# Rescheduling of the Q products, output projections, expert mixes and K/weight loads over the attention loop's slots

A Trainium2 kernel in raw Bass, reviewed for correctness before it was run.

## The reference

~~~python
import numpy as np
import jax
import jax.numpy as jnp
def _softmax(x, axis=-1):
    return jax.nn.softmax(x, axis=axis)
def _gelu(x):
    return jax.nn.gelu(x, approximate=True)
def _silu(x):
    return jax.nn.silu(x)
def _sigmoid(x):
    return jax.nn.sigmoid(x)
def _layernorm(x, axis=-1, eps=1e-05):
    m = jnp.mean(x, axis=axis, keepdims=True)
    v = jnp.var(x, axis=axis, keepdims=True)
    return (x - m) / jnp.sqrt(v + eps)
def _scatter_add(tgt, idx, src, axis=0):
    return tgt.at[idx].add(src)
def _segment_sum(src, seg, n):
    return jax.ops.segment_sum(src, seg, n)
kernel_name = 'mk_flamingo_gated_d2_seqx_r4_84d505'
def setup_inputs(seed: int=0):
    np.random.seed(seed)
    _w = jnp.asarray
    def _rec_inputs():
        import jax
        import jax.numpy as jnp
        _rk = jax.random.key(seed)
        x = -0.000125 + 0.9999 * jax.random.normal(jax.random.fold_in(_rk, 1), (2, 512, 1024), jnp.float32)
        _lenS = 512 - jax.random.randint(jax.random.fold_in(_rk, 7), (2,), 0, max(1, 512 // 4) + 1, jnp.int32)
        _lenS2 = 1024 - jax.random.randint(jax.random.fold_in(_rk, 8), (2,), 0, max(1, 1024 // 4) + 1, jnp.int32)
        _ctx_4096P = jax.random.normal(jax.random.fold_in(_rk, 11), (2, 16, 1024), jnp.float32)
        _ctx_4096c = jax.random.dirichlet(jax.random.fold_in(_rk, 511), 0.3 * jnp.ones((16,), jnp.float32), (2, 1024))
        _ctx_4096t = jnp.einsum('bsk,bkd->bsd', _ctx_4096c, _ctx_4096P)
        _ctx_4096t = _ctx_4096t * jax.lax.rsqrt(jnp.mean(jnp.square(_ctx_4096t)) + 1e-12) * 0.953939
        ctx_4096 = -5.72187e-05 + 0.999849 * (_ctx_4096t + 0.3 * jax.random.normal(jax.random.fold_in(_rk, 611), (2, 1024, 1024), jnp.float32))
        _g = jax.random.normal(jax.random.fold_in(_rk, 9001), (2, 2), jnp.float32)
        _g = jnp.sign(_g) * jnp.maximum(jnp.abs(_g), 1.0) + (_g == 0) * 1.0
        g_xattn = _g[0]
        g_ffn = _g[1]
        return (x, ctx_4096, g_xattn, g_ffn)
    x, ctx_4096, g_xattn, g_ffn = _rec_inputs()
    def _L0_xattn_setup():
        import jax, jax.numpy as jnp
        import numpy as np
        QMIN = 0.0
        QMAX = 255.0
        def fake_quant(x, scale, zp):
            s = scale.reshape(())
            z = zp.reshape(())
            q = jnp.clip(jnp.round(x / s + z), QMIN, QMAX)
            return (q - z) * s
        key = jax.random.key(seed)
        k1, k2 = jax.random.split(key)
        B, M, K, N = (4, 512, 1024, 1024)
        x1 = jax.random.normal(k1, (B, M, K), dtype=jnp.float32)
        x2 = jax.random.normal(k2, (B, K, N), dtype=jnp.float32)
        x1_scale = jnp.full((1,), 8.0 / 255.0, dtype=jnp.float32)
        x1_zp = jnp.full((1,), 128.0, dtype=jnp.float32)
        x2_scale = jnp.full((1,), 8.0 / 255.0, dtype=jnp.float32)
        x2_zp = jnp.full((1,), 128.0, dtype=jnp.float32)
        return {'x1': x1, 'x2': x2, 'x1_scale': x1_scale, 'x1_zp': x1_zp, 'x2_scale': x2_scale, 'x2_zp': x2_zp}
    _L0_xattn_all = _L0_xattn_setup()
    _L0_xattn_in = {k: v for k, v in _L0_xattn_all.items() if k in ('x1_scale', 'x1_zp', 'x2_scale', 'x2_zp')}
    del _L0_xattn_all
    def _L0_ffn_setup():
        import math
        import jax, jax.numpy as jnp
        import numpy as np
        SCALING = 16.0 / 32.0
        def real_fourier_orthogonal_multiply(c):
            n = c.shape[-1]
            sqrt_n = math.sqrt(n)
            pair_scale = math.sqrt(n / 2.0)
            max_f = (n - 1) // 2
            work = c.astype(jnp.float32)
            dc = (work[..., 0] * sqrt_n)[..., None].astype(jnp.complex64)
            cos = work[..., 1:1 + 2 * max_f:2] * pair_scale
            sin = work[..., 2:2 + 2 * max_f:2] * pair_scale
            mid = (cos - 1j * sin).astype(jnp.complex64)
            parts = [dc, mid]
            if n % 2 == 0:
                parts.append((work[..., -1] * sqrt_n)[..., None].astype(jnp.complex64))
            spectrum = jnp.concatenate(parts, axis=-1)
            return jnp.fft.irfft(spectrum, n=n, axis=-1).astype(c.dtype)
        key = jax.random.key(seed)
        ks = jax.random.split(key, 9)
        B, S, D_in, D_out, R0, R1, E = (4, 512, 1024, 1024, 32, 8, 3)
        x = jax.random.normal(ks[0], (B, S, D_in), dtype=jnp.float32)
        W_base = jax.random.normal(ks[1], (D_out, D_in), dtype=jnp.float32) * 0.02
        b_base = jax.random.normal(ks[2], (D_out,), dtype=jnp.float32) * 0.02
        enc0 = jax.random.normal(ks[3], (R0, D_in), dtype=jnp.float32) * 0.02
        enc1 = jax.random.normal(ks[4], (R1, D_in), dtype=jnp.float32) * 0.02
        coefs0 = jax.random.normal(ks[5], (E, D_out, R0), dtype=jnp.float32) * 0.02
        coefs1 = jax.random.normal(ks[6], (E, D_out, R1), dtype=jnp.float32) * 0.02
        mask0 = jax.random.randint(ks[7], (E, D_out, R0), 0, 2).astype(bool)
        mask1 = jax.random.randint(ks[8], (E, D_out, R1), 0, 2).astype(bool)
        return dict(x=x, W_base=W_base, b_base=b_base, enc0=enc0, enc1=enc1, coefs0=coefs0, coefs1=coefs1, mask0=mask0, mask1=mask1)
    _L0_ffn_all = _L0_ffn_setup()
    _L0_ffn_in = {k: v for k, v in _L0_ffn_all.items() if k in ('W_base', 'b_base', 'enc0', 'enc1', 'coefs0', 'coefs1', 'mask0', 'mask1')}
    del _L0_ffn_all
    def _L1_xattn_setup():
        import jax, jax.numpy as jnp
        import numpy as np
        B, Q, D = (8, 64, 1024)
        CTX = 1024
        H, KV, HD = (16, 4, 96)
        G = H // KV
        key = jax.random.key(seed)
        ks = jax.random.split(key, 6)
        s = 0.02
        return {'latents': jax.random.normal(ks[0], (B, Q, D), jnp.float32), 'context': jax.random.normal(ks[1], (B, CTX, D), jnp.float32), 'Wq': jax.random.normal(ks[2], (H * HD, D), jnp.float32) * s, 'Wk': jax.random.normal(ks[3], (KV * HD, D), jnp.float32) * s, 'Wv': jax.random.normal(ks[4], (KV * HD, D), jnp.float32) * s, 'Wo': jax.random.normal(ks[5], (D, H * HD), jnp.float32) * s}
    _L1_xattn_all = _L1_xattn_setup()
    _L1_xattn_in = {k: v for k, v in _L1_xattn_all.items() if k in ('Wq', 'Wk', 'Wv', 'Wo')}
    del _L1_xattn_all
    def _L1_ffn_setup():
        import jax, jax.numpy as jnp
        import numpy as np
        K_TOP = 8
        key = jax.random.key(seed)
        k1, k2, k3 = jax.random.split(key, 3)
        B, S, H, E = (4, 1024, 1024, 64)
        hidden_states = jax.random.normal(k1, (B, S, H), dtype=jnp.float32)
        router_weight = jax.random.normal(k2, (E, H), dtype=jnp.float32)
        router_bias = jnp.zeros((E,), dtype=jnp.float32)
        expert_bias = jax.random.normal(k3, (E, H), dtype=jnp.float32) * 0.1
        return {'hidden_states': hidden_states, 'router_weight': router_weight, 'router_bias': router_bias, 'expert_bias': expert_bias}
    _L1_ffn_all = _L1_ffn_setup()
    _L1_ffn_in = {k: v for k, v in _L1_ffn_all.items() if k in ('router_weight', 'router_bias', 'expert_bias')}
    del _L1_ffn_all
    return {'x': x, 'ctx_4096': ctx_4096, 'g_xattn': g_xattn, 'g_ffn': g_ffn, 'L0_xattn_x1_scale': _L0_xattn_in['x1_scale'], 'L0_xattn_x1_zp': _L0_xattn_in['x1_zp'], 'L0_xattn_x2_scale': _L0_xattn_in['x2_scale'], 'L0_xattn_x2_zp': _L0_xattn_in['x2_zp'], 'L0_ffn_W_base': _L0_ffn_in['W_base'], 'L0_ffn_b_base': _L0_ffn_in['b_base'], 'L0_ffn_enc0': _L0_ffn_in['enc0'], 'L0_ffn_enc1': _L0_ffn_in['enc1'], 'L0_ffn_coefs0': _L0_ffn_in['coefs0'], 'L0_ffn_coefs1': _L0_ffn_in['coefs1'], 'L0_ffn_mask0': _L0_ffn_in['mask0'], 'L0_ffn_mask1': _L0_ffn_in['mask1'], 'L1_xattn_Wq': _L1_xattn_in['Wq'], 'L1_xattn_Wk': _L1_xattn_in['Wk'], 'L1_xattn_Wv': _L1_xattn_in['Wv'], 'L1_xattn_Wo': _L1_xattn_in['Wo'], 'L1_ffn_router_weight': _L1_ffn_in['router_weight'], 'L1_ffn_router_bias': _L1_ffn_in['router_bias'], 'L1_ffn_expert_bias': _L1_ffn_in['expert_bias']}
def reference(x, ctx_4096, g_xattn, g_ffn, L0_xattn_x1_scale, L0_xattn_x1_zp, L0_xattn_x2_scale, L0_xattn_x2_zp, L0_ffn_W_base, L0_ffn_b_base, L0_ffn_enc0, L0_ffn_enc1, L0_ffn_coefs0, L0_ffn_coefs1, L0_ffn_mask0, L0_ffn_mask1, L1_xattn_Wq, L1_xattn_Wk, L1_xattn_Wv, L1_xattn_Wo, L1_ffn_router_weight, L1_ffn_router_bias, L1_ffn_expert_bias):
    import jax
    import jax.numpy as jnp
    def _L0_xattn_ref(x1, x2, x1_scale, x1_zp, x2_scale, x2_zp):
        import jax, jax.numpy as jnp
        import numpy as np
        QMIN = 0.0
        QMAX = 255.0
        def fake_quant(x, scale, zp):
            s = scale.reshape(())
            z = zp.reshape(())
            q = jnp.clip(jnp.round(x / s + z), QMIN, QMAX)
            return (q - z) * s
        q1 = fake_quant(x1, x1_scale, x1_zp)
        q2 = fake_quant(x2, x2_scale, x2_zp)
        return jnp.matmul(q1, q2)
    def _L0_ffn_ref(x, W_base, b_base, enc0, enc1, coefs0, coefs1, mask0, mask1):
        import math
        import jax, jax.numpy as jnp
        import numpy as np
        SCALING = 16.0 / 32.0
        def real_fourier_orthogonal_multiply(c):
            n = c.shape[-1]
            sqrt_n = math.sqrt(n)
            pair_scale = math.sqrt(n / 2.0)
            max_f = (n - 1) // 2
            work = c.astype(jnp.float32)
            dc = (work[..., 0] * sqrt_n)[..., None].astype(jnp.complex64)
            cos = work[..., 1:1 + 2 * max_f:2] * pair_scale
            sin = work[..., 2:2 + 2 * max_f:2] * pair_scale
            mid = (cos - 1j * sin).astype(jnp.complex64)
            parts = [dc, mid]
            if n % 2 == 0:
                parts.append((work[..., -1] * sqrt_n)[..., None].astype(jnp.complex64))
            spectrum = jnp.concatenate(parts, axis=-1)
            return jnp.fft.irfft(spectrum, n=n, axis=-1).astype(c.dtype)
        base = jnp.einsum('bsd,od->bso', x, W_base) + b_base
        e0 = jnp.einsum('bsd,rd->bsr', x, enc0)
        e1 = jnp.einsum('bsd,rd->bsr', x, enc1)
        w0 = coefs0 * mask0.astype(coefs0.dtype)
        w1 = coefs1 * mask1.astype(coefs1.dtype)
        decoded = jnp.einsum('bsr,eor->ebso', e0, w0) + jnp.einsum('bsr,eor->ebso', e1, w1)
        transformed = real_fourier_orthogonal_multiply(decoded)
        update = transformed.sum(axis=0)
        return base + update * SCALING
    def _L1_xattn_ref(latents, context, Wq, Wk, Wv, Wo):
        import jax, jax.numpy as jnp
        import numpy as np
        B, Q, D = (8, 64, 1024)
        CTX = 1024
        H, KV, HD = (16, 4, 96)
        G = H // KV
        b, q_len, _ = latents.shape
        hidden = jnp.concatenate([context, latents], axis=1)
        s_len = hidden.shape[1]
        q = (latents @ Wq.T).reshape(b, q_len, H, HD)
        k = (hidden @ Wk.T).reshape(b, s_len, KV, HD)
        v = (hidden @ Wv.T).reshape(b, s_len, KV, HD)
        q = q.transpose(0, 2, 1, 3).reshape(b, KV, G, q_len, HD)
        k = k.transpose(0, 2, 1, 3)
        v = v.transpose(0, 2, 1, 3)
        scale = 1.0 / jnp.sqrt(jnp.asarray(HD, q.dtype))
        scores = jnp.einsum('bkgqd,bksd->bkgqs', q, k) * scale
        attn = jax.nn.softmax(scores.astype(jnp.float32), axis=-1).astype(q.dtype)
        out = jnp.einsum('bkgqs,bksd->bkgqd', attn, v)
        out = out.reshape(b, H, q_len, HD).transpose(0, 2, 1, 3).reshape(b, q_len, H * HD)
        return out @ Wo.T
    def _L1_ffn_ref(hidden_states, router_weight, router_bias, expert_bias):
        import jax, jax.numpy as jnp
        import numpy as np
        K_TOP = 8
        B, S, H = hidden_states.shape
        E = router_weight.shape[0]
        T = B * S
        flat = hidden_states.reshape(T, H)
        logits = jnp.einsum('th,eh->te', flat, router_weight) + router_bias
        scores = jax.nn.softmax(logits, axis=-1)
        topk_w, topk_idx = jax.lax.top_k(scores, K_TOP)
        w_sum = topk_w.sum(axis=-1, keepdims=True)
        w_dense = jnp.zeros((T, E), dtype=scores.dtype).at[jnp.arange(T)[:, None], topk_idx].add(topk_w)
        bias_mix = jnp.einsum('te,eh->th', w_dense, expert_bias)
        out = flat * w_sum + bias_mix
        return out.reshape(B, S, H)
    x = x + jnp.tanh(g_xattn[0]) * _L0_xattn_ref(_layernorm(x, axis=-1), ctx_4096, L0_xattn_x1_scale, L0_xattn_x1_zp, L0_xattn_x2_scale, L0_xattn_x2_zp)
    x = x + jnp.tanh(g_ffn[0]) * _L0_ffn_ref(_layernorm(x, axis=-1), L0_ffn_W_base, L0_ffn_b_base, L0_ffn_enc0, L0_ffn_enc1, L0_ffn_coefs0, L0_ffn_coefs1, L0_ffn_mask0, L0_ffn_mask1)
    x = x + jnp.tanh(g_xattn[1]) * _L1_xattn_ref(_layernorm(x, axis=-1), ctx_4096, L1_xattn_Wq, L1_xattn_Wk, L1_xattn_Wv, L1_xattn_Wo)
    x = x + jnp.tanh(g_ffn[1]) * _L1_ffn_ref(_layernorm(x, axis=-1), L1_ffn_router_weight, L1_ffn_router_bias, L1_ffn_expert_bias)
    return x
_drawn_inputs = setup_inputs
def setup_inputs(seed=0):
    import zlib
    import numpy as np
    out = dict(_drawn_inputs(seed))
    spreads = {'g_ffn': (-1.0, 0.6), 'L1_ffn_router_bias': (0.0, 0.8)}
    factors = {'L0_ffn_b_base': 8.0,
     'L0_ffn_enc0': 8.0,
     'L0_ffn_enc1': 8.0,
     'L0_ffn_coefs0': 8.0,
     'L0_ffn_coefs1': 8.0,
     'L1_xattn_Wq': 8.0,
     'L1_xattn_Wk': 8.0,
     'L1_xattn_Wv': 7.404,
     'L1_xattn_Wo': 7.137,
     'L1_ffn_router_weight': 8.0,
     'L1_ffn_expert_bias': 8.0}
    for name, (base, spread) in spreads.items():
        noise = np.random.default_rng([zlib.crc32(name.encode()), seed]).standard_normal(out[name].shape)
        drawn = base * np.exp(spread * noise) if base else spread * noise
        out[name] = jnp.asarray(drawn.astype(out[name].dtype))
    for name, factor in factors.items():
        out[name] = (out[name] * factor).astype(out[name].dtype)
    return out
~~~

## The kernel before

This version passed the check below.

Parts that the change does not touch are left out, as marked.

~~~python
from contextlib import ExitStack
import concourse.bass as bass
from concourse import mybir
from concourse.alu_op_type import AluOpType as ALU
ACT = mybir.ActivationFunctionType
F32 = mybir.dt.float32
F16 = mybir.dt.float16
U8 = mybir.dt.uint8
I32 = mybir.dt.int32
AX = mybir.AxisListType.X
P = 128
D = 1024
NC = D // P
B, QL, CTX = 2, 512, 1024
NT = B * QL // P
TPB = QL // P
SL = CTX + QL
NS = SL // P
KV, G, HD = 4, 4, 96
KVD = KV * HD
QG = G * HD
NJ = QG // P
VW = 2 * HD
HP = 32
E, R = 3, 40
R2, RK = 64, 104
NE, TOP = 64, 8
EPS = 1e-5
MAGIC = 1.5 * 2.0 ** 23
MID = 128.0
QMAX = 255.0
WS = 64.0
SCALE = 1.0 / float(HD) ** 0.5
RING = 4
LAG = 3
NSB = SL // 512
TS = B * KV
UPS = TPB * G
NU = TS * UPS
PT = 4
HSLAB = 2 * NC * P
HI, LO = 0, 1
def flamingo(nc, x_d, ctx_d, ctx_t_d, par_d, ident_d, wk_d, wv_d, wq_d, wo_d, wb_d, bb_d, ft_d,
             coef_d, mask_d, enc_d, rw_d, rb_d, eb_d, out_d):
    with ExitStack() as ctx:
        def sb(name, shape, dt):
            return ctx.enter_context(nc.sbuf_tensor(name, shape, dt))
        def sem(name):
            return ctx.enter_context(nc.semaphore(name))
# ... lines 50 to 60 left out
        def view(region, start, n, dt=F16):
            per = 2 if (dt == F32 and region.dtype == F16) else 1
            v = region[:, start:start + n * per]
            return v.bitcast(F32) if per == 2 else v
        wk = view(region_w, 0, 2 * NC * KVD).rearrange("p (h c n) -> p h c n", h=2, c=NC)
        wv = view(region_w, 2 * NC * KVD, 2 * NC * KVD).rearrange("p (h c n) -> p h c n", h=2, c=NC)
# ... lines 67 to 145 left out
        ps = ctx.enter_context(nc.psum_tensor("ps", [P, 8, 512], F32))
        S1, Z1, S2, Z2 = 4, 5, 6, 7
        RS1, RS2, ALPHA, CC, CR, CK, TGW, D1, D2, TMP = range(10)
        k_dram = nc.dram_tensor("k_scratch", (B, 2, KVD, SL), F16).ap()
        v_dram = nc.dram_tensor("v_scratch", (B, KV, P, NS, VW), F16).ap()
# ... lines 151 to 155 left out
        wsum_step, wsum_hi, wsum_ok = sem("wsum_step"), sem("wsum_hi"), sem("wsum_ok")
        w_hi, w_split = sem("w_hi"), sem("w_split")
        c_hi, c_split = sem("c_hi"), sem("c_split")
        n_aff, n_clip, n_done = sem("n_aff"), sem("n_clip"), sem("n_done")
# ... lines 160 to 176 left out
        cast_hi, cast_lo = sem("cast_hi"), sem("cast_lo")
        turned = [sem(f"turned{r}") for r in range(4)]
        ff_ready, ff_ok = sem("ff_ready"), sem("ff_ok")
        k_ld = [sem(f"k_ld{b}") for b in range(B)]
        v_ld = [sem(f"v_ld{b}") for b in range(B)]
        q_ready, q_hi, q_free, q_set, q_dup = (
            sem(n) for n in ("q_ready", "q_hi", "q_free", "q_set", "q_dup"))
        sc_ready, max_ok, e32_ok, exp_ok, plo_ok, pv_ok = (
            sem(n) for n in ("sc_ready", "max_ok", "e32_ok", "exp_ok", "plo_ok", "pv_ok"))
        q_ld = [sem(f"q_ld{b}") for b in range(B)]
        pt_hi_ld = [sem(f"pt_hi_ld{r}") for r in range(PT)]
        pt_lo_ld = [sem(f"pt_lo_ld{r}") for r in range(PT)]
        inv_ok, part_ok, o_ok = sem("inv_ok"), sem("part_ok"), sem("o_ok")
        o_hi_ok, o_lo_ok, wo_ready, wo_free = (sem(n) for n in ("o_hi_ok", "o_lo_ok", "wo_ready", "wo_free"))
        o_ld = [sem(f"o_ld{r}") for r in range(2)]
        y4_ok, y4_hi, y4_lo = sem("y4_ok"), sem("y4_hi"), sem("y4_lo")
        k4_st, v4_st = sem("k4_st"), sem("v4_st")
        lt_ready, lt_hi, lt_lo = sem("lt_ready"), sem("lt_hi"), sem("lt_lo")
        y7_ok, t7_ready, t7_hi, t7_lo = sem("y7_ok"), sem("t7_ready"), sem("t7_hi"), sem("t7_lo")
        turned4 = [sem(f"turned4_{r}") for r in range(2)]
        lg_ready, lg_step, lg_ok, ex_ok = (sem(n) for n in ("lg_ready", "lg_step", "lg_ok", "ex_ok"))
        top_ok, rest_step, x6_ok = sem("top_ok"), sem("rest_step"), sem("x6_ok")
        top_step, wt_ok, wx_ready, wx_ok, xs_ok, mix_ready, fin_ok = (
            sem(n) for n in ("top_step", "wt_ok", "wx_ready", "wx_ok", "xs_ok", "mix_ready", "fin_ok"))
        out_st = sem("out_st")
        def cols(t, start, n):
            return t[:, bass.ds(start, n)]
        def x_tile(i, start=0, n=D):
            return cols(x_res, i * D + start, n)
        def slab(i, h):
            return cols(ln_t, i * HSLAB + h * NC * P, NC * P)
        def batch_slabs(b):
            return cols(ln_t, b * TPB * HSLAB, TPB * HSLAB).rearrange(
                "p (t h c k) -> p t h c k", t=TPB, h=2, c=NC)
        def bank(i, n=512, m=P):
            return ps[0:m, i, 0:n]
        def wide(i, dt=F32):
            if dt == F16:
                return ps[:, i, :].bitcast(F16)
            return ps[:, i:i + 2, :].rearrange("p b n -> p (b n)")
        def split_passes(a, b):
            return ((a(HI), b(HI)), (a(HI), b(LO)), (a(LO), b(HI)))
        CY_B, CY_F, CY_WB, CY_WQ0, CY_E, CY_G = 0, 8, 10, 12, 13, 14
        W_WQ0, W_E, W_G = 2 * RING, 3 * RING, 4 * RING
        EB_CUTS = (0, 384, 704, D)
        TOP_STEPS = 4
        LN1, LN2, LN3, LN4 = 0, NT, 2 * NT, 3 * NT
        N_Y2, N_Y3 = (0, 1, 2, 3, 4, 6, 8, 10), (5, 7, 9, 11, 12, 13, 14, 15)
        def landed(n):
            return 32 * (n // 4 + 1)
        Q_AT = {4: (0, 0), 5: (0, 1), 8: (1, 0), 9: (1, 1), 10: (2, 0), 11: (2, 1)}
        Q_AT_FIRST = {2: (0, 0), 3: (0, 1), 5: (1, 0), 7: (1, 1), 9: (2, 0), 11: (2, 1)}
        V_AT = {0: 2, 1: 3}
        WO_AT = {2: 4, 3: 5, 6: 6, 7: 7, 12: 0, 13: 1, 14: 2, 15: 3}
        WO_AT_LAST = {1: 4, 2: 5, 5: 6, 6: 7, 9: 0, 10: 1, 13: 2, 14: 3}
        WO_SPLIT, WQ_SPLIT = {7: 0, 8: 1, 9: 2, 10: 3}, {12: 0, 13: 1, 14: 2, 15: 3}
        WQ_LOAD, WO_LOAD = {8: 0, 9: 1, 10: 2, 11: 3}, {3: 0, 4: 1, 5: 2, 6: 3}
        KV_LOAD = {1: 0, 2: 1, 7: 2, 12: 3, 13: 4}
        LAST = NU - UPS
        STATS4 = {-2: 0, 0: 1, 3: 2, 7: 3, 11: 4, 15: 5}
        NORM4 = {-1: 0, 1: 1, 4: 2, 8: 3, 12: 4}
        LOW4 = {0: 0, 2: 1, 5: 2, 9: 3, 13: 4}
        ROUTE = {2: 0, 4: 1, 7: 2, 11: 3, 15: 4}
        CHOOSE = {3: 0, 5: 1, 8: 2, 12: 3}
        CHOOSE_REST = {4: 0, 6: 1, 9: 2, 13: 3}
        TURN_W = {5: 0, 8: 1, 10: 2, 14: 3}
        SCALE_X = {5: 0, 8: 1, 10: 2, 14: 3}
        MIX = {7: (0, 0), 8: (0, 1), 11: (1, 0), 12: (1, 1), 15: (2, 0)}
        STORE = {9: 0, 13: 1}
        def wo_n(g):
            return W_G + 2 * RING * g
        def wq_n(g):
            return W_G + 2 * RING * (g - 1) + RING if g else W_WQ0
        def q_at(m):
            t, u = m // UPS, m % UPS
            return (Q_AT_FIRST if t == 0 else Q_AT if t < TS - 1 else {}).get(u)
        def q_rows(j):
            own, last = slice(0, HD), slice(j * 32, (j + 1) * 32)
            return ((j, own, own), (G - 1, last, slice(HD, P)))
        def q_end(m):
            return q_at(m)[0] if q_at(m) and q_at(m)[1] != 0 else None
        def q_done(t):
            return max(u for u, (j, part) in (Q_AT_FIRST if t == 0 else Q_AT).items() if j == NJ - 1)
        def wo_at(m):
            t, u = m // UPS, m % UPS
            w = (WO_AT if t < TS - 1 else WO_AT_LAST).get(u)
            if w is None or (w >= 4 and t == 0):
                return None
            return 8 * (t - 1 if w >= 4 else t) + w
        def o_at(m):
            return (m - 7) // 4 if m >= 7 and m % 4 == 3 else None
        def use(m, r):
            return 16 * (m // r + 1)
        block = ctx.enter_context(nc.Block())
        @block.sync
        def _(sp):
            def ring(s, dst, src, used=None, count=0):
                if used is not None:
                    sp.wait_ge(used, count)
                sp.dma_start(dst, src).then_inc(ld[s], 16)
            def pair(s, n):
                return stage[:, s, 0:2 * n].rearrange("p (c n) -> p c n", c=2)
            def load_ctx_t(t, used=None, count=0, pieces=range(RING)):
                b, half = t // 2, t % 2
                src = ctx_t_d[b].rearrange("(c p) s -> p c s", p=P)
                for s in pieces:
                    ring(s, pair(s, QL), src[:, 2 * s:2 * s + 2, half * QL:(half + 1) * QL], used, count + s)
            def load_ctx(b, n):
                used, count = (n_done, NC * b + n - RING + 1) if n >= RING else (c_split, RING * (2 * b + 1) + n + 1)
                ring(n % RING, stage[:, n % RING, :], ctx_d[b, n * P:(n + 1) * P, :], used, count)
            def load_x(i):
                sp.dma_start(x_tile(i), x_d[i * P:(i + 1) * P, :]).then_inc(x_ld, 16)
            def store_keys(t, b, s0):
                sp.wait_ge(k_lo_ok, NJ * (t + 1))
                for h in (HI, LO):
                    dst = k_dram[b, h].rearrange("(j p) s -> p j s", p=P)[:, :, s0:s0 + QL]
                    sp.dma_start(dst, k_out[:, :, h, :]).then_inc(k_stored, 16)
            def store_values(t, b, s0):
# ... lines 295 to 366 left out
            for n in range(NC):
                used, count = (f_used, RING + n + 1) if n < RING else (we_ok, n - RING + 1)
                ring(n % RING, stage[:, n % RING, :], wb_d[n * P:(n + 1) * P, :], used, count)
            sp.wait_ge(xc_ok, NT)
            sp.dma_start(bias_rows, bb_d).then_inc(bb_ld, 16)
            def load_wq(g, s):
                sp.wait_ge(w_split, wo_n(g - 1) + s + 1 if g else 0)
                ring(s, pair(s, QG), wq_d[g * P:(g + 1) * P, 2 * s:2 * s + 2, :])
            def load_wo(g, s):
                sp.wait_ge(w_split, wq_n(g) + s + 1 if g else W_E + s + 1)
                dst = stage[:, s, 0:NJ * 256].rearrange("p (j n) -> p j n", j=NJ)
                ring(s, dst, wo_d[g * P:(g + 1) * P, :, s * 256:(s + 1) * 256])
            def load_k(t, piece):
# ... lines 380 to 383 left out
                elif piece == 1:
                    src = k_dram[b, HI, g * HD:g * HD + 2 * HP, :].rearrange("(n d) s -> d n s", n=2)
                    sp.dma_start(k_head[HD:P, b, :, :], src).then_inc(k_ld[b], 16)
                else:
                    r = piece - 2
                    src = k_dram[b, HI, g * HD + 2 * HP:(g + 1) * HD, r * 512:(r + 1) * 512]
# ... lines 390 to 403 left out
            for n in range(4, 2 * NT):
                turn(n, N_Y2.index(n) if n in N_Y2 else N_Y3.index(n))
            store_k(0)
            sp.wait_ge(k4_st, 32)
# ... lines 408 to 417 left out
            load_v(0)
            ring(0, stage[:, 0, 0:NC * NE], rw_d, w_split, W_WQ0 + 1)
            for s in range(1, RING):
                c0, c1 = EB_CUTS[s - 1:s + 1]
                ring(s, stage[:, s, 0:c1 - c0], eb_d[:, c0:c1], w_split, W_WQ0 + s + 1)
            sp.wait_ge(v_lo_ok, 5 * 4 + 2)
            sp.dma_start(v_dram[1].rearrange("k p s w -> p k s w")[:, :, CTX // P:CTX // P + 2, :], v_out[:, :, 0:2, :]
                         ).then_inc(v4_st, 16)
            sp.wait_ge(k4_st, 64)
            sp.wait_ge(v4_st, 32)
            def spread_low_q(t, n):
                b = t % B
                sp.wait_ge(q_free, 2 * NJ * (t + 1))
                sp.dma_start(q_head[HD:P, b, 0:NJ, n, :], q_rest[b][n * HP:(n + 1) * HP, 0:NJ, :]).then_inc(q_ld[b], 16)
            def copy_last_q(t):
                b = t % B
                sp.wait_ge(q_ld[b], 64 * ((t + t % 2) // 2) - 32)
                for n in range(2):
                    sp.dma_start(q_rest[b][n * HP:(n + 1) * HP, :, :], q_rest[b][2 * HP:HD, :, :]).then_inc(q_ld[b], 16)
            def turn_o(k):
                if k >= 2:
                    sp.wait_ge(wo_ready, 2 * k - 2)
                sp.wait_ge(o_lo_ok, k + 1)
                sp.dma_start_transpose(o_t[:, k % 2, :, :, :].rearrange("p h j q -> p (h j) q"),
                                       o_cast[:, :, :].rearrange("p h n -> p (h n)")).then_inc(o_ld[k % 2], 16)
            def turn4(i):
                sp.wait_ge(y4_lo, i + 1)
                sp.dma_start_transpose(cols(ln_t, i * HSLAB, HSLAB).rearrange("p (c k) -> p c k", c=2 * NC),
                                       y4_cast[:, i % 2, :, :].rearrange("p h d -> p (h d)")).then_inc(turned4[i % 2], 16)
            def store(i):
                sp.wait_ge(fin_ok, 2 * i + 2)
                sp.dma_start(out_d[i * P:(i + 1) * P, :], x_tile(i)).then_inc(out_st, 16)
            for m in range(NU):
                t, u = m // UPS, m % UPS
                if o_at(m) is not None and m < NU - 1:
                    turn_o(o_at(m))
                if m - LAST in LOW4:
                    turn4(LOW4[m - LAST])
                if m >= PT:
                    sp.wait_ge(pv_ok, m - PT + 1)
                sp.wait_ge(exp_ok, m + 1)
                sp.dma_start_transpose(pt_hi[:, m % PT, :, :], p_hi[:, m % 2, :]).then_inc(pt_hi_ld[m % PT], 16)
                if t < TS - 1 and u == q_done(t) + 1:
                    spread_low_q(t + 1, 1)
                if t < TS - 1 and u == q_done(t) + 2:
                    copy_last_q(t + 1)
                sp.wait_ge(plo_ok, m + 1)
                sp.dma_start_transpose(pt_lo[:, m % PT, :, :], p_lo[:, m % 2, :]).then_inc(pt_lo_ld[m % PT], 16)
                if m == 1:
                    sp.wait_ge(v_lo_ok, 6 * 4)
                    sp.dma_start(v_dram[1].rearrange("k p s w -> p k s w")[:, :, CTX // P + 2:NS, :], v_last[:, :, :, :]
                                 ).then_inc(v4_st, 16)
                if t < TS - 1 and u == q_done(t):
                    spread_low_q(t + 1, 0)
                piece = KV_LOAD.get(u)
                if piece is not None and t < TS - 1:
                    if piece == 0 and t > 0:
                        sp.wait_ge(pv_ok, UPS * t)
                    if piece < 3:
                        load_k(t + 1, piece)
                    elif piece == 3:
                        load_k(t + 1, 3)
                        load_k(t + 1, 4)
                    else:
                        if t == 0:
                            sp.wait_ge(v4_st, 48)
                        load_v(t + 1)
                if t % 2 == 0 and u in WQ_LOAD and t < TS - 2:
                    load_wq(t // 2 + 1, WQ_LOAD[u])
                if t == 0 and u in WO_LOAD:
                    load_wo(0, WO_LOAD[u])
                if t % 2 == 1 and u in WO_LOAD and t < TS - 1:
                    load_wo(t // 2 + 1, WO_LOAD[u])
                if m - LAST in STORE:
                    store(STORE[m - LAST])
            turn4(5)
            store(2)
            turn4(6)
            for i in range(3, NT - 1):
                store(i)
            for half in range(2):
                hs = slice(half * 512, (half + 1) * 512)
                sp.wait_ge(fin_ok, 2 * NT - 1 + half)
                sp.dma_start(out_d[(NT - 1) * P:NT * P, hs], x_tile(NT - 1, half * 512, 512)).then_inc(out_st, 16)
            sp.wait_ge(out_st, 16 * (NT + 1))
        @block.tensor
        def _(pe):
            def passes(out, pairs, first, last):
                for n, (a, b) in enumerate(pairs):
                    ins = nc.tensor.matmul(out, a, b, start=first and n == 0, stop=last and n == len(pairs) - 1)
                return ins
            def by_tile(out):
                return out.rearrange("p (t k) -> p t k", t=TPB)
            def project_k(t, chunk_wait, x_of, shape=lambda out: out):
                if t > 0:
                    pe.wait_ge(k_lo_ok, NJ * t)
                for c in range(NC):
                    chunk_wait(c)
                    for j in range(NJ):
                        ins = passes(shape(bank(j)), split_passes(lambda h: wk[:, h, c, j * P:(j + 1) * P],
                                                                  lambda h: x_of(c, h)), c == 0, c == NC - 1)
                        if c == NC - 1:
                            ins.then_inc(k_ready, 1)
            def key_terms(chunks, hw, hx, first=False, last=False):
                for c in chunks:
                    for j in range(NJ):
                        ins = nc.tensor.matmul(bank(j), wk[:, hw, c, j * P:(j + 1) * P], ctx_t[:, 0, c, hx, :],
                                               start=first, stop=last and c == chunks[-1])
                        if last and c == chunks[-1]:
                            ins.then_inc(k_ready, 1)
            def first_keys():
# ... lines 529 to 535 left out
                for s in range(RING):
                    chunks = (1,) if s == 0 else (2 * s, 2 * s + 1)
                    pe.wait_ge(c_hi, s + 1)
                    pe.wait_ge(w_hi, s + 1)
                    key_terms(chunks, HI, HI)
                    pe.wait_ge(w_split, s + 1)
                    key_terms(chunks, LO, HI)
                    pe.wait_ge(c_split, s + 1)
# ... lines 544 to 564 left out
            def values_landed(c):
                if c % 2 == 0:
                    pe.wait_ge(w_split, RING + c // 2 + 1)
            def fourier(chunks):
                for c in chunks:
# ... lines 570 to 581 left out
            for t in range(4):
                half = t % 2
                if t == 0:
                    first_keys()
                else:
                    project_k(t, keys_landed(t), lambda c, h: ctx_t[:, half, c, h, :])
                for tt in range(TPB):
# ... lines 589 to 592 left out
                    project_v(t, tt, lambda c, h: ctx_t[:, half, c, h, tt * P:(tt + 1) * P],
                              values_landed if t == 0 and tt == 0 else lambda c: None)
                if t == 2:
                    pe.wait_ge(const_ok, 1)
# ... lines 597 to 667 left out
            def value_product(at, tt):
                pe.wait_ge(v_lo_ok, 5 * 4 + tt - 1 if tt < 2 else 5 * 4 + tt)
                for c in range(NC):
                    ins = passes(bank(at, KVD), split_passes(lambda h: latent(TPB + tt)(c, h), lambda h: wv[:, h, c, :]),
# ... lines 672 to 674 left out
            def q_parts(b, j):
                src = ln_t[:, b * TPB * HSLAB:(b + 1) * TPB * HSLAB].rearrange(
                    "p (t h c k) -> p t h c k", t=TPB, h=2, c=NC)
                for c in range(NC):
                    for n, (hw, hx) in enumerate(((HI, HI), (HI, LO), (LO, HI))):
                        yield c, n, wq[:, hw, c, j * P:(j + 1) * P], src[:, :, hx, c, :]
            def q_product(at, b, j, part):
                for c, n, a, x in q_parts(b, j):
                    if part is not None and c // (NC // 2) != part:
                        continue
                    if part is None and j == 0 and c % 2 == 0 and n == 0:
                        pe.wait_ge(w_split, W_WQ0 + c // 2 + 1)
                    ins = nc.tensor.matmul(by_tile(bank(at)), a, x,
                                           start=c == 0 and n == 0, stop=c == NC - 1 and n == 2)
# ... lines 689 to 698 left out
            def score_rest(m, start):
                b, qt, h = m // UPS % B, m % UPS // G, m % G
                for r in range(NSB):
                    rows = slice(HP * r, HP * (r + 1))
# ... lines 703 to 705 left out
            def scores(m):
                t, u = m // UPS, m % UPS
                b, qt, h = t % B, u // G, u % G
                if u == 0:
# ... lines 710 to 724 left out
                if rest_behind:
                    ins = score_rest(m, False)
                    if m >= 2:
# ... lines 728 to 730 left out
                        score_rest(m + 1, True)
                ins.then_inc(sc_ready, 1)
            def weigh(m):
                t, u = m // UPS, m % UPS
                b = t % B
                if u == 0:
# ... lines 737 to 741 left out
                for i in range(NS):
                    nc.tensor.matmul(bank(6, VW), pt_hi[:, m % PT, i, :], v_head[:, b, i, :],
                                     start=i == 0, stop=False, skip_group_check=True)
                    ins = nc.tensor.matmul(bank(6, HD), pt_lo[:, m % PT, i, :], v_head[:, b, i, 0:HD],
                                           start=False, stop=i == NS - 1, skip_group_check=True)
                ins.then_inc(pv_ok, 1)
            for j in range(NJ):
                if j == 2:
                    pe.wait_ge(q_free, 2)
                q_product(6 + j % 2, 0, j, None)
            value_product(4, 1)
            def router(at, i):
                pe.wait_ge(turned4[i % 2], use(i, 2))
                router_last(at, i)
            def router_last(at, i):
                for c in range(NC):
                    ins = passes(bank(at, NE), split_passes(lambda h: slab(i, h)[:, c * P:(c + 1) * P],
                                                            lambda h: rw[:, c, h * NE:(h + 1) * NE]), c == 0, c == NC - 1)
                ins.then_inc(lg_ready, 1)
            def expert_turn(at, i):
                pe.wait_ge(wt_ok, i + 1)
                nc.tensor.transpose(wide(at, F16)[:, 0:P], w_tok[:, i % 2, :], ident_h[:, :]).then_inc(wx_ready, 1)
            def expert_mix(at, i, half):
                pe.wait_ge(wx_ok, i + 1)
                hs = slice(half * 512, (half + 1) * 512)
                nc.tensor.matmul(bank(at), w_exp[:, i % 2, :], eb_hi[:, hs], start=True, stop=False)
                nc.tensor.matmul(bank(at), w_exp[0:NE, i % 2, :], eb_lo[:, hs], start=False, stop=True
                                 ).then_inc(mix_ready, 1)
            def side_free(m):
                before = range(m)
                if 0 < m < UPS:
                    pe.wait_ge(v_lo_ok, 5 * 4 + 2 + sum(v in V_AT for v in before))
                pe.wait_ge(q_free, 2 * (NJ + sum(q_end(v) is not None for v in before)))
                if any(wo_at(v) is not None for v in before):
                    pe.wait_ge(wo_free, sum(wo_at(v) is not None for v in before))
                if any(v - LAST in MIX for v in before):
                    pe.wait_ge(fin_ok, sum(v - LAST in MIX for v in before))
            pe.wait_ge(k_lo_ok, 6 * NJ)
            for m in range(NU):
                t, u = m // UPS, m % UPS
                if m == 1:
                    pe.wait_ge(v_lo_ok, 5 * 4 + 2)
                scores(m)
                last = m - LAST
                if last in ROUTE:
                    pe.wait_ge(o_ok, m - LAG)
                    router(6, ROUTE[last])
                if last in TURN_W:
                    pe.wait_ge(o_ok, m - LAG)
                    expert_turn(6, TURN_W[last])
                w = wo_at(m)
                if m in V_AT:
                    side_free(m)
                    value_product(7, V_AT[m])
                elif q_at(m) is not None:
                    j, part = q_at(m)
                    if part != 1:
                        pe.wait_ge(w_split, wq_n((t + 1) // 2) + RING)
                        side_free(m)
                    q_product(7, (t + 1) % B, j, part)
                elif w is not None:
                    pe.wait_ge(w_split, wo_n(w // 16) + RING // 2 * (w % 2 + 1))
                    side_free(m)
                    out_product(7, w)
                elif last in MIX:
                    side_free(m)
                    expert_mix(7, *MIX[last])
                if m >= LAG:
                    if last in ROUTE:
                        pe.wait_ge(lg_step, ROUTE[last] + 1)
                    if last in TURN_W:
                        pe.wait_ge(wx_ok, TURN_W[last] + 1)
                    weigh(m - LAG)
            def keep_busy(n):
                for _ in range(n):
                    nc.tensor.matmul(bank(3), ones_h[:, :], eb_hi[:, 0:512], start=True, stop=True)
            def turn_last(at, k, js):
                for j in js:
                    ins = nc.tensor.transpose(bank(at)[:, j * P:(j + 1) * P], o_tok[:, k % 2, j * P:(j + 1) * P],
                                              ident[:, :])
                ins.then_inc(lt_ready, 1)
            def out_last(at, k, half, js):
                for j in js:
                    ins = passes(bank(at), split_passes(lambda h: o_t[:, k % 2, h, j, :],
                                                        lambda h: wo[:, h, j, half * 512:(half + 1) * 512]),
                                 j == 0, j == NJ - 1)
                if j == NJ - 1:
                    ins.then_inc(wo_ready, 1)
            pe.wait_ge(e32_ok, NU - 1)
            pe.wait_ge(o_ok, NU - 4)
            turn_last(0, 30, (0, 1, 2))
            pe.wait_ge(fin_ok, 5)
            expert_mix(7, 2, 1)
            weigh(NU - 3)
            pe.wait_ge(lt_lo, 1)
            out_last(1, 30, 0, (0, 1, 2))
            out_last(2, 30, 1, (0, 1))
            weigh(NU - 2)
            out_last(2, 30, 1, (2,))
            pe.wait_ge(e32_ok, NU)
            expert_mix(5, 3, 0)
            pe.wait_ge(o_ok, NU - 1)
            turn_last(4, 31, (0, 1))
            weigh(NU - 1)
            pe.wait_ge(lt_lo, 2)
            out_last(0, 31, 0, (0, 1))
            pe.wait_ge(o_ok, NU)
            turn_last(4, 31, (2,))
# ... lines 850 to 895 left out
        def _(act):
# ... lines 897 to 1053 left out
            for i in range(TPB):
                norm2(i, N_Y2[i - 2] if i >= 2 else None)
            act.wait_ge(xc_ok, NT)
            for i in range(1, NT + 1):
# ... lines 1058 to 1076 left out
            def take_q(n, at):
                act.wait_ge(q_ready, n + 1)
                t, j = n // NJ, n % NJ
                if t >= B:
                    act.wait_ge(sc_ready, UPS * (t - 1))
                for h, rows, part in q_rows(j):
                    if t == 0:
                        both = bank(at)[part, :].unsqueeze(1).broadcast_to((part.stop - part.start, 2, 512))
                        ins = nc.scalar.activation(q_head[rows, 0, h, :, :], both, ACT.Copy, scale=SCALE)
                    else:
                        ins = nc.scalar.activation(q_head[rows, t % B, h, 0, :], bank(at)[part, :], ACT.Copy, scale=SCALE)
                    ins.then_inc(q_hi, 1)
            def double_q(t, h):
                act.wait_ge(q_hi, 2 * (NJ * t + min(h, NJ - 1)) + (2 if h == G - 1 else 1))
                copy(q_head[0:HD, t % B, h, 1, :], q_head[0:HD, t % B, h, 0, :]).then_inc(q_dup, 1)
            def take_o(k):
# ... lines 1093 to 1129 left out
            for m in range(NU):
                t, u = m // UPS, m % UPS
                last = m - LAST
                if o_at(m) is not None and m < NU - 1:
# ... lines 1134 to 1200 left out
        def _(dve):
# ... lines 1202 to 1229 left out
            def split_kv_weights(w, s):
                cs, k = slice(2 * s, 2 * s + 2), (wk, wv)[w]
                dve.wait_ge(w_hi, RING * w + s + 1)
                minus(k[:, LO, cs, :], w_land[:, w, cs, :], k[:, HI, cs, :]).then_inc(w_split, 1)
            def quant_ctx(b, n):
                s = n % RING
# ... lines 1236 to 1256 left out
            dve.wait_ge(w_hi, 1)
            minus(wk[:, LO, 1, :], w_land[:, 0, 1, :], wk[:, HI, 1, :]).then_inc(w_split, 1)
            for s in range(1, RING):
                split_kv_weights(0, s)
# ... lines 1261 to 1334 left out
            def add_low_rank(c):
                s = c % RING
                dve.wait_ge(ld[s], 16 * (CY_WB + c // RING + 1))
                for half in range(2):
                    part = stage[:, s, half * 512:(half + 1) * 512]
                    dve.wait_ge(dl_ready, 2 * c + half + 1)
                    nc.vector.scalar_tensor_tensor(part, part, WS, bank((4, 6)[c % 2] + half), ALU.mult, ALU.add
                                                   ).then_inc(we_sum, 1)
            def add_cross(i):
# ... lines 1344 to 1402 left out
            def split_wq(n, s):
                dve.wait_ge(w_hi, n + 1)
                minus(wq[:, LO, 2 * s:2 * s + 2, :], stage[:, s, 0:2 * QG].rearrange("p (c n) -> p c n", c=2),
                      wq[:, HI, 2 * s:2 * s + 2, :]).then_inc(w_split, 1)
            def take_low_q(n, at):
                t, j = n // NJ, n % NJ
                own, last, rest = q_head[:, t % B, j, :, :], q_head[:, t % B, G - 1, :, :], q_rest[t % B]
                first, second, third = (slice(HP * r, HP * (r + 1)) for r in range(NJ))
                part = slice(HD, P)
                def low(out, rows, hi):
                    return nc.vector.scalar_tensor_tensor(out, bank(at)[rows, :], SCALE, hi, ALU.mult, ALU.subtract)
                if 0 < n < NJ:
                    dve.wait_ge(q_set, n)
                dve.wait_ge(q_hi, 2 * n + 1)
                low(q_low[0:HD, :] if t == 0 else rest[0:HD, j, :], slice(0, HD), own[0:HD, 0, :]).then_inc(q_free, 1)
                dve.wait_ge(q_hi, 2 * n + 2)
                slice_hi = last[HP * j:HP * (j + 1), 0, :]
                low(last[part, j, :] if j < 2 else rest[third, G - 1, :], part, slice_hi).then_inc(q_free, 1)
                if t > 0:
                    return
                dve.wait_ge(q_free, 2 * n + 1)
                nc.vector.tensor_copy(own[part, 0, :], q_low[first, :])
                nc.vector.tensor_copy(own[part, 1, :], q_low[second, :])
                for r in (first, second, third):
                    ins = nc.vector.tensor_copy(rest[r, j, :], q_low[third, :])
# ... lines 1428 to 1438 left out
            def row_max(m):
                dve.wait_ge(sc_ready, m + 1)
                rows = ps[:, NSB * (m % 2):NSB * (m % 2 + 1), :].rearrange("p b n -> p (b n)")
                nc.vector.reduce_max(p_max[:, m % 4:m % 4 + 1], rows, axis=AX, negate=True).then_inc(max_ok, 1)
# ... lines 1443 to 1445 left out
            def take_out(m):
# ... lines 1447 to 1451 left out
                dve.wait_ge(inv_ok, m + 1)
                dve.wait_ge(pv_ok, m + 1)
                nc.vector.tensor_scalar(o_part[:, :], bank(6, VW)[:, HD:VW], d, None, ALU.mult).then_inc(part_ok, 1)
                dve.wait_ge(part_ok, m + 1)
# ... lines 1456 to 1502 left out
            def add_mix(at, i, half, scaled=None):
                xh = x_tile(i, half * 512, 512)
                dve.wait_ge(xs_ok, i + 1 if scaled is None else scaled)
                dve.wait_ge(mix_ready, 2 * i + half + 1)
                nc.vector.scalar_tensor_tensor(xh, bank(at), mscale[:, i:i + 1], xh, ALU.mult, ALU.add
# ... lines 1508 to 1515 left out
            minus(rw[:, :, NE:2 * NE], stage[:, 0, 0:NC * NE].rearrange("p (c n) -> p c n", c=NC), rw[:, :, 0:NE]
                  ).then_inc(w_split, 1)
            for s in range(1, RING):
                c0, c1 = EB_CUTS[s - 1:s + 1]
                dve.wait_ge(w_hi, W_E + s + 1)
                minus(eb_lo[:, c0:c1], stage[0:NE, s, 0:c1 - c0], eb_hi[0:NE, c0:c1]).then_inc(w_split, 1)
            dve.wait_ge(rb_ld, 16)
            for m in range(NU):
                t, u = m // UPS, m % UPS
                last = m - LAST
                row_max(m)
# ... lines 1527 to 1538 left out
                if wo_at(m) is not None:
                    add_out(7, wo_at(m))
                if last in MIX:
                    add_mix(7, *MIX[last])
                if m >= LAG:
                    take_out(m - LAG)
# ... lines 1545 to 1591 left out
        def _(pool):
# ... lines 1593 to 1605 left out
            def sum_chunks(b, chunks):
                for n in chunks:
                    rows = cols(q2, (NC * b + n) * D, D)
                    pool.wait_ge(n_done, NC * b + n + 1)
                    if n == 1:
                        if b > 0:
                            pool.wait_ge(cs_ready, 2 * b)
                        ins = tt(csum, cols(q2, NC * b * D, D), rows, ALU.add)
                    else:
                        pool.wait_ge(csum_step, (NC - 2) * b + n - 1)
                        ins = tt(csum, csum, rows, ALU.add)
                    ins.then_inc(csum_ok if n == NC - 1 else csum_step, 1)
            def add_columns(b):
                pool.wait_ge(cs_ok, 2 * b + 2)
# ... lines 1620 to 1679 left out
            def split_wq(n, s):
                pool.wait_ge(w_hi, n + 1)
                tt(wq[:, LO, 2 * s:2 * s + 2, :], stage[:, s, 0:2 * QG].rearrange("p (c n) -> p c n", c=2),
                   wq[:, HI, 2 * s:2 * s + 2, :], ALU.subtract).then_inc(w_split, 1)
            def split_wo(n, s):
                pool.wait_ge(w_hi, n + 1)
                cs = slice(s * 256, (s + 1) * 256)
                tt(wo[:, LO, :, cs], stage[:, s, 0:NJ * 256].rearrange("p (j n) -> p j n", j=NJ), wo[:, HI, :, cs],
                   ALU.subtract).then_inc(w_split, 1)
            def choose_rest(i):
                k, one = i % 2, slice(i, i + 1)
# ... lines 1691 to 1706 left out
            for m in range(NU):
                t, u = m // UPS, m % UPS
                if m - LAST in CHOOSE_REST:
                    choose_rest(CHOOSE_REST[m - LAST])
# ... lines 1711 to 1720 left out
                if t % 2 == 0 and u in WQ_SPLIT and t < TS - 2:
                    split_wq(wq_n(t // 2 + 1) + WQ_SPLIT[u], WQ_SPLIT[u])
                if m - LAST in STATS4:
                    deviations(STATS4[m - LAST], LN4)
# ... lines 1725 to 1728 left out
def kernel(x, ctx_4096, g_xattn, g_ffn, L0_xattn_x1_scale, L0_xattn_x1_zp, L0_xattn_x2_scale, L0_xattn_x2_zp,
# ... lines 1730 to 1781 left out
    aps = [nc.dram_tensor(f"{name}_in", a.shape, I32 if name == "mask" else F32, kind="ExternalInput").ap()
           for name, a in host.items()]
    out = nc.dram_tensor("out", (B * QL, D), F32, kind="ExternalOutput").ap()
# ... lines 1785 to 1788 left out
~~~

## The change

The change spreads the side work of the attention loop more evenly over the 16 units of each head group. The first Q product of the next group moves to units 1 and 2, and its first half starts once half of `wq` has been split. K loads start at unit 0 as soon as the scores of the buffer's earlier user are done. In the last group, output projections run one unit later where needed and expert mixes move earlier, so that bank 7 work fills otherwise idle slots.

~~~diff
--- before.py
+++ after.py
@@ -223,16 +223,16 @@
         LN1, LN2, LN3, LN4 = 0, NT, 2 * NT, 3 * NT
         N_Y2, N_Y3 = (0, 1, 2, 3, 4, 6, 8, 10), (5, 7, 9, 11, 12, 13, 14, 15)
         def landed(n):
             return 32 * (n // 4 + 1)
-        Q_AT = {4: (0, 0), 5: (0, 1), 8: (1, 0), 9: (1, 1), 10: (2, 0), 11: (2, 1)}
+        Q_AT = {1: (0, 0), 2: (0, 1), 8: (1, 0), 9: (1, 1), 10: (2, 0), 11: (2, 1)}
         Q_AT_FIRST = {2: (0, 0), 3: (0, 1), 5: (1, 0), 7: (1, 1), 9: (2, 0), 11: (2, 1)}
         V_AT = {0: 2, 1: 3}
-        WO_AT = {2: 4, 3: 5, 6: 6, 7: 7, 12: 0, 13: 1, 14: 2, 15: 3}
-        WO_AT_LAST = {1: 4, 2: 5, 5: 6, 6: 7, 9: 0, 10: 1, 13: 2, 14: 3}
+        WO_AT = {3: 4, 5: 5, 6: 6, 7: 7, 12: 0, 13: 1, 14: 2, 15: 3}
+        WO_AT_LAST = {2: 4, 3: 5, 5: 6, 6: 7, 10: 0, 11: 1, 14: 2, 15: 3}
         WO_SPLIT, WQ_SPLIT = {7: 0, 8: 1, 9: 2, 10: 3}, {12: 0, 13: 1, 14: 2, 15: 3}
-        WQ_LOAD, WO_LOAD = {8: 0, 9: 1, 10: 2, 11: 3}, {3: 0, 4: 1, 5: 2, 6: 3}
-        KV_LOAD = {1: 0, 2: 1, 7: 2, 12: 3, 13: 4}
+        WQ_LOAD, WO_LOAD = {8: 0, 9: 1, 10: 2, 12: 3}, {3: 0, 4: 1, 5: 2, 6: 3}
+        KV_LOAD = {0: 0, 1: 1, 2: 2, 7: 3, 13: 4}
         LAST = NU - UPS
         STATS4 = {-2: 0, 0: 1, 3: 2, 7: 3, 11: 4, 15: 5}
         NORM4 = {-1: 0, 1: 1, 4: 2, 8: 3, 12: 4}
         LOW4 = {0: 0, 2: 1, 5: 2, 9: 3, 13: 4}
@@ -240,9 +240,9 @@
         CHOOSE = {3: 0, 5: 1, 8: 2, 12: 3}
         CHOOSE_REST = {4: 0, 6: 1, 9: 2, 13: 3}
         TURN_W = {5: 0, 8: 1, 10: 2, 14: 3}
         SCALE_X = {5: 0, 8: 1, 10: 2, 14: 3}
-        MIX = {7: (0, 0), 8: (0, 1), 11: (1, 0), 12: (1, 1), 15: (2, 0)}
+        MIX = {7: (0, 0), 8: (0, 1), 9: (1, 0), 12: (1, 1), 13: (2, 0)}
         STORE = {9: 0, 13: 1}
         def wo_n(g):
             return W_G + 2 * RING * g
         def wq_n(g):
@@ -471,9 +471,9 @@
                     spread_low_q(t + 1, 0)
                 piece = KV_LOAD.get(u)
                 if piece is not None and t < TS - 1:
                     if piece == 0 and t > 0:
-                        sp.wait_ge(pv_ok, UPS * t)
+                        sp.wait_ge(sc_ready, UPS * t)
                     if piece < 3:
                         load_k(t + 1, piece)
                     elif piece == 3:
                         load_k(t + 1, 3)
@@ -794,10 +794,10 @@
                     side_free(m)
                     value_product(7, V_AT[m])
                 elif q_at(m) is not None:
                     j, part = q_at(m)
+                    pe.wait_ge(w_split, wq_n((t + 1) // 2) + (RING // 2 if part == 0 else RING))
                     if part != 1:
-                        pe.wait_ge(w_split, wq_n((t + 1) // 2) + RING)
                         side_free(m)
                     q_product(7, (t + 1) % B, j, part)
                 elif w is not None:
                     pe.wait_ge(w_split, wo_n(w // 16) + RING // 2 * (w % 2 + 1))
~~~

## The check

The check is the build for the chip, then a run in the instruction-level simulator with its race detector on. The run must end, and the outputs must be finite and agree with the reference within bounds. The ways it can end:

A. it passes
B. a data race: two accesses to the same memory (SBUF, PSUM or DRAM) that nothing orders, a PSUM bank conflict among them
C. a semaphore race: a wait that different increments can meet, or an increment or clear that is not ordered with a wait and can change what the wait sees
D. deadlock or hang: instructions wait on each other for ever, whether the build finds the cycle, the simulator stops, or the run times out
E. NaN or inf turns up in an output or on the way
F. wrong values: finite, but they differ from the reference by more than the check allows
G. a read of memory that was never written or still holds another tile's data, or an access out of bounds
H. the build refuses the kernel: no space, an operand or instruction that the hardware rules do not allow, or a check of the builder such as low-precision accumulation
I. the chip stops the program with an error

## The review, before the run

**K loads.** `load_k(t + 1, piece)` writes buffer `(t+1)%2`, last read by the scores of group t-1. `sp.wait_ge(sc_ready, UPS * t)` covers all of those, and the earlier `exp_ok, m + 1` wait already implies it, so it cannot hang. A look-ahead `score_rest(m + 1, True)` at the last unit of t-1 would read group t, the other buffer.

**V loads.** The dropped `pv_ok` wait also protected `v_head`. Piece 4 is still at u=13, where `sp.wait_ge(pv_ok, m - PT + 1)` gives UPS*t+10. Safe.

**First K piece at m=0.** It now precedes the `v_lo_ok, 6 * 4` wait at m=1. This matters only if `k_head[:, 1]` shares bytes with `wv` or the latents. The allocation is not shown, so a small doubt remains.

**Q products.** For t=1..6, Q uses units 1,2,8..11 and WO uses 3,5,6,7,12..15, with no overlap. Part 0 reads chunks 0..3, which are splits s=0,1, so `RING // 2` is the right count; part 1 waits for all four. Pool makes these splits in order at u=12..15 of the even group. `take_q` waits `sc_ready, UPS * (t - 1)` before it overwrites `q_head`, and DVE follows through `q_hi`.

**WQ load s=3.** It moves to u=12 and its Pool split is at u=15. The stage slot is guarded by `w_split`.

**o_t reuse.** `turn_o(k)` needs `wo_ready` 2k-2. For k=29 at u=11 of the last group that is 56, reached by product 55 at u=6. For k=28 at u=7 it is 54, reached by product 53 at u=3. No cycle.

**LN4 statistics.** In the last group, tiles 2, 4 and 5 finish in the same unit as their `STATS4` entry (3, 11, 15). `deviations` sits late in Pool's iteration, and no visible line makes `add_out` depend on it.

**Expert mixes.** Slots 7,8,9,12,13 are disjoint from WO's 2,3,5,6,10,11,14,15. `wx_ok` 2 is awaited at u=8 and `wx_ok` 3 at u=10, before the mixes at 9 and 13. The order of `(i, half)` is kept, so the `fin_ok`, `mix_ready` and store counts hold.

**Bank 7 after the loop: the place that deserves the least trust.** Inside the loop `side_free(m)` waits for every earlier reader of bank 7. After the loop the only guard is `pe.wait_ge(fin_ok, 5)` before `expert_mix(7, 2, 1)`.

Before the change, unit 15 held `MIX[15] = (2, 0)`. Its `side_free` collected all `wo_free` counts, and `fin_ok` 5 then meant that bank 7 was empty. Now the fifth mix is at unit 13, and units 14 and 15 hold output products 58 and 59 in bank 7. `fin_ok` reaches 5 without saying anything about them.

At m=127 PE writes product 59 to bank 7, runs `weigh(124)` and leaves the loop. It waits for `e32_ok` 127, `o_ok` 124 and `fin_ok` 5; `expert_mix` itself adds only `wx_ok` 3. Then it writes bank 7 with `start=True`.

DVE reads product 59 through `add_out(7, wo_at(m))` in its iteration m=127. `o_ok` 124 comes from `take_out(123)`, in iteration 126, before that read. `e32_ok` 127 concerns unit 126. `fin_ok` 5 is from iteration 124.

There are 4+48+8 = 60 output products, so a wait for `wo_free` 60 would be needed; it is not there. `weigh(125)` could bring a later `o_ok` wait, but it comes after the mix.

So a PE write and a DVE read of one bank are unordered. The Trainium skill's PSUM page says that such accesses must be guarded by bank and quadrant and that the hardware does not arbitrate. Timing may often let DVE win, because `weigh(124)` lies between, but nothing enforces it.

**Numerics, shapes and dtypes** are unchanged.

Chances: A 7%, B 83%, C 2%, D 4%, E 0.5%, F 2%, G 0.5%, H 0.5%, I 0.5%.

Forecast: B

## The result

The version failed with a data race.

~~~text
PsumBankConflict: PSUM bank conflict (core 0): PE WRITE(ps) and the earlier DVE READ(ps) both use PSUM bank 7, partitions 0-31, and nothing orders them: the earlier instruction is DVE instruction #1010 and engine PE is only synchronized with DVE instructions through #1008. Two engines may not access one 2048-byte PSUM bank within the same 32-partition quadrant at the same time, reads included and whether or not their bytes overlap (here partitions 0-127 on DVE and 0-127 on PE): the bank is one single-ported RAM per partition and the hardware does not arbitrate. On trn2 the NEFF runs to completion and NRT reports TRAINIUM_NC_ERROR_TYPE_PSUM_COLLISION (NRT_EXEC_COMPLETED_WITH_ERR, code 1004), a colliding read can return corrupted data and a colliding Activation or DVE write is mostly dropped; measured for every pairing of a PE write, an Activation read or write and a DVE read or write in one block, clean across quadrants and across banks. Order the two with a semaphore wait, or put them on different banks. (neuron-cc's scheduler fences such pairs, in a pass concourse does not run; Tile serializes the accesses to each PSUM bank.)
Prior Instruction I-13456 : DVE TensorScalarPtr wait:S[wo_ready]>=60 out=[dt.float32@x_res_set+5632:[[8192, 128], [1, 512]]] in=[dt.float32@ps_set+3584:[[4096, 128], [1, 512]], dt.float32@tg_set+1:[[4, 128], [1, 1]], dt.float32@x_res_set+5632:[[8192, 128], [1, 512]]] op0=AluOpType.mult reverse0=False op1=AluOpType.add reverse1=False apply_transpose=False is_tensor_scalar_addr=False is_scalar_tensor_tensor=True is_tensor_tensor_scan=False negate_second_output=False  update:S[wo_free]++1
Current Instruction I-9388 :  PE Matmult wait:S[wx_ok]>=3 out=[dt.float32@ps_set+3584:[[4096, 128], [1, 512]]] in=[dt.float16@region_s_set+1536:[[2048, 128], [1, 512]], dt.float16@w_exp_set:[[256, 128], [1, 128]]] start_tensor_calc=True stop_tensor_calc=False tile_size=(128, 128) tile_position=(0, 0) 
~~~

## The repair

A later version passed the same check. Against the failing version:

~~~diff
--- before.py
+++ after.py
@@ -825,18 +825,19 @@
                     ins = passes(bank(at), split_passes(lambda h: o_t[:, k % 2, h, j, :],
                                                         lambda h: wo[:, h, j, half * 512:(half + 1) * 512]),
                                  j == 0, j == NJ - 1)
                 if j == NJ - 1:
                     ins.then_inc(wo_ready, 1)
             pe.wait_ge(e32_ok, NU - 1)
             pe.wait_ge(o_ok, NU - 4)
             turn_last(0, 30, (0, 1, 2))
             pe.wait_ge(fin_ok, 5)
+            pe.wait_ge(wo_free, 60)
             expert_mix(7, 2, 1)
             weigh(NU - 3)
             pe.wait_ge(lt_lo, 1)
             out_last(1, 30, 0, (0, 1, 2))
             out_last(2, 30, 1, (0, 1))
             weigh(NU - 2)
             out_last(2, 30, 1, (2,))
             pe.wait_ge(e32_ok, NU)
             expert_mix(5, 3, 0)
~~~

## Why

**The fault.** Bank 7 is shared inside the attention loop by value products, Q products, output products and expert mixes. `side_free(m)` keeps it safe: before each new use it waits for the earlier readers, by counts of `v_lo_ok`, `q_free`, `wo_free` and `fin_ok`.

The printed code after the loop does not call `side_free`. The one count of a bank 7 reader that it awaits before the first use of the bank there, `expert_mix(7, 2, 1)`, is `pe.wait_ge(fin_ok, 5)`.

Before the change that count was enough. `MIX` ended with `15: (2, 0)`, and `WO_AT_LAST` ended at unit 14. At m = 112 + 15 = 127, `side_free` collected all output products and then the fifth mix took the bank. Once `fin_ok` reached 5, the last reader of bank 7 was done.

The change turned that order round through two lines. `MIX` now ends with `13: (2, 0)`, and `WO_AT_LAST` now ends with `14: 2, 15: 3`. The fifth mix runs at m = 125, and output products 58 and 59 follow at m = 126 and m = 127. The guard after the loop was left as it was. It also became empty, because `side_free(126)` already waits for `fin_ok` 5.

**The counts.** Group 0 has 4 output products, because `wo_at` drops those with `w >= 4`. Groups 1 to 6 have 8 each and group 7 has 8, so there are 60. Product 59, the last, is 8·7 + 3 at unit 15.

`side_free(127)` waits for `wo_free` 59, the products before it. No printed PE wait between product 59 and the mix names `wo_free` 60. `ROUTE` has an entry for unit 15, so PE does wait for `lg_step` 5 before `weigh(124)`; the instruction that raises it is not printed, but the message shows that this wait does not order the read. `TURN_W` has no entry for unit 15, so `wx_ok` is not awaited there. `o_ok` 124 comes from `take_out(123)`, which DVE runs at m = 126.

**The message.** The earlier instruction is a DVE read at `ps_set+3584`. Since 3584 = 7·512, that is bank 7. It waits for `S[wo_ready]>=60`, so it is the reader of the sixtieth product, and it updates `wo_free`. Its destination, `x_res_set+5632`, is 5·1024 + 512, the right half of tile 5.

The current instruction is a PE matmul into the same bank with `start_tensor_calc=True` and a wait for `S[wx_ok]>=3`. That is the first matmul of an `expert_mix` of tile 2. Mix (2, 0) at m = 125 precedes product 59, so this is `expert_mix(7, 2, 1)` after the loop. PE is ordered with DVE through #1008, and the read is #1010.

**The repair.** It adds one line, `pe.wait_ge(wo_free, 60)`, directly before the mix. The message shows that the reading instruction itself raises `wo_free`, so count 60 means that the read has finished. Products issued after the loop come later on PE, so they cannot supply that count early. This is a cure: the missing edge now exists.

The old `fin_ok` 5 line stays and does no work, since DVE reads product 59 after it adds the fifth mix.

The rest of the change stayed as it was in the version that passed. The new Q slots, the `sc_ready` wait for K loads, the half count of `w_split` and the load slots are therefore not part of this failure.

**Not settled.** The identity of #1008 is not shown. Nor is it shown whether the read and the write would really overlap, since `weigh(124)` lies between the two PE uses of bank 7.

## On a chip

The fault could do harm on a chip: the Trainium skill's page "PSUM — Partial Sum Buffer" says that a TensorE write and a VectorE read of one bank and quadrant at the same time are not arbitrated, raise an error status at the end of the run and can return wrong data to the reader. Even without a collision in one cycle, the mix's `start=True` matmul could overwrite product 59 before DVE adds it to tile 5. Whether the timing lets either happen was not run.

## The review in hindsight

The review was right, in both the letter and the place. The deciding step was to ask who used bank 7 last before the loop ended: "Now the fifth mix is at unit 13, and units 14 and 15 hold output products 58 and 59 in bank 7." It then went through the waits printed after the loop, placed `o_ok` 124 and `fin_ok` 5 in DVE's order, and counted 4+48+8 = 60 products. It passed over the `lg_step` 5 wait that `ROUTE[15]` puts between product 59 and `weigh(124)`; the message shows that this wait does not order the read. The wait it called missing, `wo_free` 60, is the line that the repair adds.

One number is wrong. The review says "`fin_ok` 5 is from iteration 124", but `MIX` has `13: (2, 0)` and `LAST` is 112, so the iteration is 125. The conclusion does not change, because 125 is still before 127.

It also missed a shorter proof that `fin_ok` 5 does not help. `side_free(126)` and `side_free(127)` already require `fin_ok` 5, so the wait after the loop adds nothing after product 59 has been written.

The doubts it left open, on the K load at m=0 and on the `STATS4` entries, were not faults for this check: the repaired version keeps both and passes.

## What to carry to other kernels

When a schedule table is reordered, find the last user of each shared PSUM bank before the loop ends, and check that the first use after the loop waits for that user's reader. A wait on one consumer's count covers a bank only while that consumer is the last in line; moving another kind of work behind it empties the wait without touching its line. Count the total of each kind of use and compare it with the waits after the loop, since a helper such as `side_free` waits for the uses before its call, not for the reader of the use that follows it.
